# A change to a kernel

A Trainium2 kernel in Tile. Each change is traced through the code before it is run; then its result is given, and at the end why.

## The inputs

From the reference program:

~~~python
kernel_name = 'mk_perceiver_d1_seqx_r8_b6b185'
~~~

The reference program's inputs, by name, type and shape:

~~~text
x: float32 [16, 32, 512]
ctx_4096: float32 [16, 512, 512]
L0_xattn_W_lin1: float32 [64, 256]
L0_xattn_b_lin1: float32 [64]
L0_xattn_W_lin2: float32 [64, 256]
L0_xattn_b_lin2: float32 [64]
L0_xattn_W_conv1: float32 [32, 64]
L0_xattn_W_conv2: float32 [64, 64]
L0_xattn_W_conv3: float32 [32, 128]
L0_attn_norm_w: float32 [512]
L0_attn_in_proj_w: float32 [18560, 512]
L0_attn_conv_w: float32 [10240, 4]
L0_attn_conv_b: float32 [10240]
L0_attn_dt_bias: float32 [128]
L0_attn_A_log: float32 [128]
L0_attn_Dp: float32 [128]
L0_attn_gnorm_w: float32 [8192]
L0_attn_out_proj_w: float32 [512, 8192]
L0_ffn_w1q: float32 [1376, 128]
L0_ffn_a1: float32 [2, 512]
L0_ffn_b1: float32 [1376, 2]
L0_ffn_w3q: float32 [1376, 128]
L0_ffn_a3: float32 [2, 512]
L0_ffn_b3: float32 [1376, 2]
L0_ffn_w2q: float32 [512, 344]
L0_ffn_a2: float32 [2, 1376]
L0_ffn_b2: float32 [512, 2]
~~~

## The kernel

This version passes the check below. Parts that the changes do not touch are left out, as marked.

~~~python
from contextlib import ExitStack
import concourse.bass as bass
import concourse.tile as tile
from concourse import mybir
from concourse.masks import make_identity
from concourse._compat import with_exitstack
F32 = mybir.dt.float32
F16 = mybir.dt.float16
BF16 = mybir.dt.bfloat16
I32 = mybir.dt.int32
AF = mybir.ActivationFunctionType
ALU = mybir.AluOpType
AX = mybir.AxisListType
PSUM = bass.MemoryType.PSUM
DRAM = bass.MemoryType.DRAM
P = 128
B = 16
C = 32
D = 512
NBG = 4
M = 4
K = 10
NG = 12
NGRP = -(-D // NG)
NB = 3
QB = NB * K
NJ = NG // NB
NI = NJ * 4
CB = 3
CW = CB * NG * K
CN = CB * NG
BITS = 10
EPS = 1e-5
KR = 10
BIG = float(1 << 24)
SM = 1.0 / float(32.0 ** 0.5)
H_M, G_M, SEQ = 128, 8, 32
D_INNER = 8192
NT = D_INNER // P
TG = NT // G_M
HT = 86
NHT = 16
LR = 18
LEAD = 6
PREP = (49, 46, 42)
SPARE = 3
@with_exitstack
def kernel_body(ctx: ExitStack, tc: tile.TileContext, I, out):
    nc = tc.nc
    const = ctx.enter_context(tc.tile_pool(name="const", bufs=1))
    dram = ctx.enter_context(tc.tile_pool(name="dram", bufs=1, space=DRAM))
    id32 = const.tile([P, P], F32, name="id32")
    make_identity(nc, id32)
    ones = const.tile([P, P], F32, name="ones")
    nc.vector.memset(ones, 1.0)
    xt = const.tile([P, NBG, D], F32, name="xt")
    def rstd_steps(pool, dst, var, k, key):
        t = pool.tile([P, k], F32, tag="rs_t", name=f"rst_{key}")
        nc.vector.tensor_scalar(t, var, EPS, None, ALU.add)
        s = pool.tile([P, k], F32, tag="rs_s", name=f"rss_{key}")
        nc.scalar.activation(s, t, AF.Ln)
        r = pool.tile([P, k], F32, tag="rs_r", name=f"rsr_{key}")
        nc.scalar.activation(r, s, AF.Exp, scale=-0.5)
        yield
        h = pool.tile([P, k], F32, tag="rs_h", name=f"rsh_{key}")
# ... lines 66 to 69 left out
    def rstd(*args):
        for _ in rstd_steps(*args):
            pass
    def layernorm_steps(pool, dst, src, key):
        st = pool.tile([P, 6], F32, tag="ln_st", name=f"lnst_{key}")
        nc.vector.bn_stats(st, src)
        yield
        mv = pool.tile([P, 2], F32, tag="ln_mv", name=f"lnmv_{key}")
        nc.vector.bn_aggr(mv, st)
        r = pool.tile([P, 1], F32, tag="ln_r", name=f"lnr_{key}")
        yield from rstd_steps(pool, r, mv[:, 1:2], 1, key)
        nc.vector.tensor_scalar(dst, src, mv[:, 0:1], r, ALU.subtract, ALU.mult)
    def layernorm(*args):
        for _ in layernorm_steps(*args):
            pass
    U = const.tile([P, NBG, D], F32, name="U")
    def scan_input(pool, sq, q):
        u = U[:, q]
        yield from layernorm_steps(pool, u, xt[:, q], f"s{q}")
        nc.vector.tensor_tensor(xt[:, q], xt[:, q], u, ALU.add)
        ms = pool.tile([P, 1], F32, tag="ms", name=f"ms{q}")
        nc.scalar.activation(sq, u, AF.Square, accum_out=ms)
        yield
        nc.vector.tensor_scalar(ms, ms, 1.0 / D, None, ALU.mult)
        r = pool.tile([P, 1], F32, tag="msr", name=f"msr{q}")
        yield from rstd_steps(pool, r, ms, 1, f"ms{q}")
        nc.vector.tensor_scalar(u, u, r, None, ALU.mult)
        yield
# ... lines 98 to 100 left out
    late = ctx.enter_context(tc.tile_pool(name="late", bufs=1))
# ... lines 102 to 106 left out
class LowRank:
    def __init__(self, nc, tc, const, I):
        self.nc, self.tc, self.I = nc, tc, I
        self.weights = {
            n: const.tile([P, w], BF16, name=f"lb{n}") for n, w in (("1", HT * NHT), ("3", HT * NHT), ("2", D))
        }
        self.values = {n: const.tile([P, D], BF16, name=f"lv{n}") for n in ("1", "3", "2")}
        self.of = [const.tile([LR, 3], F32, name=f"lof{k}") for k in range(2)]
    def masks(self, pool):
        nc = self.nc
        t = pool.tile([LR, 3, 3], F32, name="lmask")
# ... lines 118 to 130 left out
    def split(self, pool, dst, src, of, key):
        nc = self.nc
        n = src.shape[-1]
        for k in range(3):
            p = pool.tile([LR, n], BF16, tag="lp", name=f"lp{key}_{k}")
            nc.vector.tensor_copy(p, src)
            if k < 2:
                nc.vector.tensor_tensor(src, src, p, ALU.subtract)
            if k == 0:
                nc.vector.tensor_scalar(dst, p, of[:, 0:1], None, ALU.mult)
            else:
                nc.vector.scalar_tensor_tensor(dst, p, of[:, k:k + 1], dst, ALU.mult, ALU.add)
    def load(self, pool, width=344):
# ... lines 144 to 147 left out
        for n, t in self.weights.items():
            for c in range(0, t.shape[-1], width):
                cols = slice(c, min(c + width, t.shape[-1]))
                w = pool.tile([LR, width], F32, tag="lw", name=f"lw{n}_{c}")[:, :cols.stop - c]
# ... lines 152 to 155 left out
def node_orders(nc, pool, tmp, ps, X, idx, id32, nid, own, others):
    NX = 3 * B
    N = 4 * B
    mn = pool.tile([NX, 1], F32, name="mn")
    nc.vector.tensor_reduce(mn, X, AX.X, ALU.min)
    mx = pool.tile([NX, 1], F32, name="mx")
    nc.vector.tensor_reduce(mx, X, AX.X, ALU.max)
    rng = pool.tile([NX, 1], F32, name="rng")
    nc.vector.tensor_tensor(rng, mx, mn, ALU.subtract)
    nc.vector.tensor_scalar(rng, rng, 1e-6, None, ALU.add)
    rc = pool.tile([NX, 1], F32, name="rc")
    nc.vector.reciprocal(rc, rng)
    nrng = pool.tile([NX, 1], F32, name="nrng")
    nc.vector.tensor_scalar(nrng, rng, -1.0, None, ALU.mult)
    q0 = pool.tile([NX, 1], F32, name="q0")
    nc.vector.tensor_scalar(q0, rc, float(2 ** BITS - 1), None, ALU.mult)
    top = pool.tile([NX, 1], F32, name="top")
    nc.vector.memset(top, float(2 ** BITS - 1))
    rem = pool.tile([NX, 1], F32, name="rem")
    nc.scalar.activation(rem, q0, AF.Identity, bias=top, scale=nrng)
    scale = pool.tile([NX, 1], F32, name="scale")
    nc.scalar.activation(scale, rem, AF.Identity, bias=q0, scale=rc)
    v = pool.tile([NX, D], F32, name="v")
    nc.vector.tensor_scalar(v, X, mn, scale, ALU.subtract, ALU.mult)
    vi = pool.tile([NX, D], I32, name="vi")
    nc.vector.tensor_copy(vi, v)
    vf = pool.tile([NX, D], F32, name="vf")
    nc.vector.tensor_copy(vf, vi)
    over = pool.tile([NX, D], F32, name="over")
# ... lines 185 to 187 left out
    pt = ps.tile([P, 4, NX], F32, tag="pt", name="pt", bufs=1)
    for c in range(4):
        nc.tensor.transpose(pt[:, c, :], vf[:, c * P:(c + 1) * P], id32[:NX, :NX])
    Q = pool.tile([P, 3, 4, B], I32, name="Q")
# ... lines 192 to 195 left out
    def new(key, n=2 * N):
        made.append(tmp.tile([P, n], I32, tag=key, name=f"{key}_{len(made)}"))
        return made[-1]
    def spread(dst, src):
        for s, mask in ((16, 0x030000FF), (8, 0x0300F00F), (4, 0x030C30C3), (2, 0x09249249)):
            sp = new("sp", 6 * N)[:, :src.shape[-1]]
            nc.vector.scalar_tensor_tensor(sp, src, s, src, ALU.logical_shift_left, ALU.bitwise_or)
            nc.vector.tensor_scalar(dst, sp, mask, None, ALU.bitwise_and)
            src = dst
    def parts(key, j):
        hi = pool.tile([P, 2 * N], I32, name=f"hi{j}")
        nc.vector.tensor_scalar(hi, key, 15, None, ALU.logical_shift_right)
        lo = pool.tile([P, 2 * N], I32, name=f"lo{j}")
# ... lines 209 to 211 left out
        for nm, src, scale in (("KH", hi, float(1 << 26)), ("KL", lo, 1.0)):
            t = pool.tile([P, 4, 2, B], F32, name=f"{nm}{j}")
# ... lines 214 to 219 left out
    def rows(keys, j, copy):
        R = 2 * B
        at = slice(R * j, R * j + R)
        made = []
        for nm, src in zip("hl", keys):
            pr = ps.tile([R, D], F32, tag="pr", name=f"pr{nm}{j}", bufs=2)
# ... lines 226 to 230 left out
            made.append((pr, pool.tile([R, 3, D], BF16, name=f"r{nm}{j}")))
# ... lines 232 to 244 left out
    S = pool.tile([P, 3, N], I32, name="S")
    spread(S.rearrange("p a n -> p (a n)"), q3.rearrange("p a n -> p (a n)"))
    key = pool.tile([P, 2, N], I32, name="key0")
# ... lines 248 to 255 left out
    for _ in rows(parts(key.rearrange("p j n -> p (j n)"), 0), 0, nc.scalar.copy):
        pass
    yield
    H = [pool.tile([P, 2, N], I32, name=f"H{i}") for i in range(3)]
# ... lines 260 to 264 left out
    def every_bit(i, k):
        m = new(f"m{i}")
        nc.vector.tensor_scalar(m, flat[i], 31 - k, 31, ALU.logical_shift_left, ALU.arith_shift_right)
        return m
    def below(i, w, k):
        nc.vector.scalar_tensor_tensor(flat[i], w, (1 << k) - 1, flat[i], ALU.bitwise_and, ALU.bitwise_xor)
    def both(key, a, b, op):
        t = new(key)
        nc.vector.tensor_tensor(t, a, b, op)
        return t
# ... lines 275 to 299 left out
    XX = pool.tile([P, 3, 2 * N], I32, name="XX")
# ... lines 301 to 306 left out
    key = pool.tile([P, 2 * N], I32, name="key1")
# ... lines 308 to 312 left out
def graph_part(nc, tc, cx, I, dram, id32, ones, xt, F0, layernorm_steps, rstd_steps, scan_input):
    cx.enter_context(tc.manual_schedule())
    gc = cx.enter_context(tc.tile_pool(name="gconst", bufs=1))
    keep = cx.enter_context(tc.tile_pool(name="gkeep", bufs=1))
    own = dram.tile([M * B, KR, D], BF16, name="own")
    others = dram.tile([M * B, KR, D], BF16, name="others")
    start = ExitStack()
    kp = start.enter_context(tc.tile_pool(name="keys", bufs=1))
    kt = start.enter_context(tc.tile_pool(name="keys_tmp", bufs=2))
    wp = start.enter_context(tc.tile_pool(name="wprep", bufs=1))
    kps = start.enter_context(tc.tile_pool(name="start_ps", bufs=1, space=PSUM))
    X = kp.tile([3 * B, D], F32, name="X")
    nc.sync.dma_start(out=X, in_=I["coords"])
    def load_x(g):
        nc.sync.dma_start(out=xt[:, g], in_=I["x"][g * P:(g + 1) * P])
    load_x(0)
    loaded = {}
    for L, co in ((1, 32), (2, 64)):
        for n, shape in (("wlA", [64, P]), ("wlC", [64, P]), ("wcT", [64, co]), ("bl", [64, 1])):
            t = wp.tile(shape, F32, name=f"{n}{L}")
            nc.sync.dma_start(out=t, in_=I[f"{n}{L}"])
            loaded[n, L] = t
    for dst, v, at in ((own, -1.0, (0, 4)), (others, 1.0, (2, 7))):
        t = kp.tile([M * B, D], BF16, name=f"sign{at[0]}")
# ... lines 337 to 339 left out
    idx = kp.tile([P, 2, 4, B], I32, name="idx")
    nc.gpsimd.iota(idx, pattern=[[0, 2], [P, 4], [0, B]], base=0, channel_multiplier=1)
    def zero(t):
        dims = " ".join("abcd"[:len(t.shape) - 1])
        nc.gpsimd.memset(t.rearrange(f"p {dims} -> p ({dims})").bitcast(F32), 0.0)
    layers = []
    for L, co in ((1, 32), (2, 64)):
        WA = [gc.tile([P, 4, 4, co], BF16, name=f"WA{L}_{k}") for k in range(3)]
        WC = gc.tile([P, co // 32, P], F32, name=f"WC{L}")
        for t in (*WA, WC):
            zero(t)
        layers.append((L, co, co // 32, WA, WC, gc.tile([P, 1], F32, name=f"HB{L}")))
    KS = []
    for k in range(2):
        kl = keep.tile([P, M, D], BF16, name=f"kl{k}")
        kr = keep.tile([P, D], BF16, name=f"kr{k}")
# ... lines 356 to 358 left out
    DD = [keep.tile([P, 4, CW + 8], F16, name=f"DD{k}") for k in range(3)]
    DX = [keep.tile([P, 4, 4, CW], F16, name=f"DX{k}") for k in range(3)]
    EN = [keep.tile([P, NI, 32], F32, name=f"EN{k}") for k in range(2)]
    rank = keep.tile([P, 4, M, B], F32, name="rank")
    F1 = [keep.tile([P, D], F32, name=f"F1_{g}") for g in range(NBG)]
    W3 = gc.tile([P, 4, P], F32, name="W3")
# ... lines 365 to 370 left out
    it2 = gc.tile([P, D], F16, name="it2")
    nc.gpsimd.iota(it2, pattern=[[2, D]], base=-(D - 1), channel_multiplier=0, allow_small_or_imprecise_dtypes=True)
    NQ = NG * K
    mL = gc.tile([P, 4, 32], BF16, name="mL")
    mR = gc.tile([P, NI * QB], BF16, name="mR")
# ... lines 376 to 380 left out
        t4 = t.rearrange("p i (n k) -> p i n k", k=K)
# ... lines 382 to 392 left out
    idb = gc.tile([P, P], BF16, name="idb")
    nc.scalar.copy(idb, id32)
    nid = kp.tile([P, P], BF16, name="nid")
    nc.scalar.mul(nid, id32, -1.0)
    orders = node_orders(nc, kp, kt, kps, X, idx, id32, nid, own, others)
    def weights(L, co, npair, WA, WC, HB):
        wa, wc, wt, bl = (loaded[n, L] for n in ("wlA", "wlC", "wcT", "bl"))
        pw = kps.tile([P, 4, co], F32, tag="w", name=f"pw{L}", bufs=2)
# ... lines 401 to 406 left out
        pc = kps.tile([P, co], F32, tag="w", name=f"pc{L}", bufs=2)
# ... lines 408 to 428 left out
        wt4 = wp.tile([64, P], F32, name=f"wtr{L}")
# ... lines 430 to 432 left out
        pb = kps.tile([P, 1], F32, tag="w", name=f"pb{L}", bufs=2)
        nc.tensor.matmul(pb, lhsT=wt4, rhs=bl, start=True, stop=True)
        nc.scalar.copy(HB, pb)
    sgn = keep.tile([P, D], BF16, name="sgn")
    def load_keys(b, methods):
        kl, kr = KS[b % 2]
        for m in methods:
            nc.sync.dma_start(out=kr[32 * m:32 * m + KR], in_=others[m * B + b])
            nc.sync.dma_start(out=kl[32 * m:32 * m + KR, m], in_=own[m * B + b])
    def compare(t, b, c, m):
        kl, kr = KS[b % 2]
        nc.tensor.matmul(t, lhsT=kl[:, m, c * P:(c + 1) * P], rhs=kr, start=True, stop=True)
        nc.scalar.activation(sgn, t, AF.Sign, accum_out=rank[:, c, m, b:b + 1])
    ranked = [0]
    HALF = 8
    FIRST = 8 * HALF
    def ranks_of(b):
        return FIRST // 2 + HALF * (b + 1) if b < 4 else 4 * M * (b + 1)
# ... lines 451 to 472 left out
    for _ in first:
# ... lines 474 to 477 left out
    for _ in second:
        pass
    next(orders)
    def first_tile(n):
        return kps.tile([P, D], F32, tag="kd", name=f"kd{n}", bufs=3)
    for n in range(3 * HALF):
        rank_step(first_tile)
    for _ in orders:
        for _ in range(2):
# ... lines 487 to 490 left out
    id30 = gc.tile([P, QB], F32, name="id30")
# ... lines 492 to 494 left out
    smc = gc.tile([P, 1], F32, name="smc")
# ... lines 496 to 498 left out
    big = cx.enter_context(tc.tile_pool(name="gbig", bufs=1))
    wk = cx.enter_context(tc.tile_pool(name="gwk", bufs=2))
    sm = cx.enter_context(tc.tile_pool(name="gsm", bufs=3))
    ps_s = cx.enter_context(tc.tile_pool(name="gps_s", bufs=2, space=PSUM))
    ps_2 = cx.enter_context(tc.tile_pool(name="gps_2", bufs=2, space=PSUM))
    ps_1 = cx.enter_context(tc.tile_pool(name="gps_1", bufs=1, space=PSUM))
    def early_tile(n):
        if n % 2:
            return ps_s.tile([P, 512], F32, tag="s", name=f"kd{n}")
        return later_tile(n)
    def later_tile(n):
        return ps_1.tile([P, D], F32, tag="misc", bufs=2, name=f"kd{n}")
    KEPT = ()
    kept = {}
    transfers = []
    def prep(g, layer, early=False):
# ... lines 515 to 520 left out
        dC = dram.tile([P, D], F32, name=f"dC{key}")
        nc.sync.dma_start(out=dC, in_=src)
        pf = ps_1.tile([P, 4, P], F32, tag="misc", bufs=2, name=f"pf{key}")
        for c in range(4):
            nc.tensor.transpose(pf[:, c], src[:, c * P:(c + 1) * P], id32)
        FT = wk.tile([P, 4, P], F32, tag="FT", name=f"FT{key}", bufs=1)
        nc.scalar.copy(FT, pf)
        yield
        F3 = [wk.tile([P, 4, P], BF16, tag=f"F3_{k}", name=f"F3_{k}{key}", bufs=1) for k in range(3)]
# ... lines 530 to 535 left out
        def share():
            c16 = wk.tile([P, D], F16, tag="c16", name=f"c16{key}", bufs=1)
            nc.vector.tensor_copy(c16, src)
            yield
            c32 = wk.tile([P, D], F32, tag="c32", name=f"c32{key}", bufs=1)
# ... lines 541 to 543 left out
            hc = wk.tile([P, npair, D], F32, tag="hc", name=f"hc{key}")
            for pr in range(npair):
                ph = ps_1.tile([P, D], F32, tag="misc", bufs=2, name=f"ph{key}_{pr}")
# ... lines 547 to 553 left out
        crep = big.tile([P, 4, D], F32, tag="crep", name=f"crep{key}", bufs=2)
        later = []
        def centre(b):
            for m in range(M):
                r = 32 * b + 8 * m
                nc.sync.dma_start(
                    out=crep[r:r + 8], in_=dC[32 * b:32 * b + 32].rearrange("(h c) n -> c h n", h=4)
                )
# ... lines 562 to 564 left out
        def tick():
            for t in list(later):
                t[0] -= 1
                if t[0] <= 0:
                    later.remove(t)
                    t[1]()
        yield
        fs = big.tile([P, 4, D + 4], F32, tag="fs", name=f"fs{key}", bufs=2)
        pend = []
        def place():
# ... lines 575 to 583 left out
            so = wk.tile([P, D], F32, tag="so", name=f"so{key}_{b}", bufs=2)
            nc.scalar.copy(so, pp)
            dS = dram.tile([P, D], F32, name=f"dS{key}_{b}")
            def store():
                nc.sync.dma_start(out=dS, in_=so)
                if not early:
                    centre(b)
                later.append([3, spread])
            def spread():
                for m in range(M):
                    r = 32 * b + 8 * m
                    nc.sync.dma_start(
                        out=fs[r:r + 8, :, :D], in_=dS[32 * m:32 * m + 32].rearrange("(h c) n -> c h n", h=4)
                    )
            later.append([2, store])
        for b in range(4):
            while ranked[0] < ranks_of(4 * g + b):
                yield False
            pp = None
            for c in range(4):
                if c == 0:
                    pp = ps_1.tile([P, D], F32, tag="pp", name=f"pp{key}_{b}")
                if at_hand and len(pend) == 2:
                    place()
                    tick()
                    yield
                ohs = [
                    wk.tile([P, 2, D], BF16, tag="oh", name=f"oh{key}_{b}_{c}_{i}", bufs=4) for i in range(2)
                ]
                for i, oh in enumerate(ohs):
                    if at_hand:
                        transfers.append((oh, kept[g, b, c, i]))
                        continue
                    for j in range(2):
                        m = 2 * i + j
                        nc.vector.tensor_scalar(
                            oh[:, j], it2, rank[:, c, m, 4 * g + b:4 * g + b + 1], None, ALU.is_equal
                        )
                    if layer == 0 and g in KEPT:
                        kept[g, b, c, i] = dram.tile([P, 2, D], BF16, name=f"k{key}_{b}_{c}_{i}")
                        def keep_it(to=kept[g, b, c, i], oh=oh):
                            nc.scalar.dma_start(out=to, in_=oh)
                        later.append([1, keep_it])
                    if i == 0:
                        tick()
                        yield
                if pend and not at_hand:
                    place()
                pend.append((b, c, ohs, pp))
                tick()
                yield
# ... lines 635 to 647 left out
    def differences(at, gi):
        fs, crep, _ = made[keys[at]]
        slot, c0 = at_piece(at, gi)
# ... lines 651 to 653 left out
        n1 = min(first + NG, D)
        half = K // 2
        if first == 0:
            for n in range(half):
                k = n + half + 1
                cen = crep[:, :, n:n + 1]
                nc.gpsimd.tensor_tensor(
                    d[:, :, n - n0, :k], fs[:, :, :k], cen.to_broadcast([P, 4, k]), ALU.subtract
                )
                if k < K:
                    nc.gpsimd.tensor_tensor(
                        d[:, :, n - n0, k:], fs[:, :, k - 1:k].to_broadcast([P, 4, K - k]),
                        cen.to_broadcast([P, 4, K - k]), ALU.subtract,
                    )
        m0 = max(first, half)
        a = fs[:, :, m0 - half:n1 - half]
        win = bass.AP(a.tensor, a.offset, [*a.ap, (1, K)])
        nc.gpsimd.tensor_tensor(
            d[:, :, m0 - n0:n1 - n0], win,
            crep[:, :, m0:n1].unsqueeze(3).to_broadcast([P, 4, n1 - m0, K]), ALU.subtract,
        )
        begun = at * NGRP + gi
        if c0 == (CB - 1) * NQ or begun in (0, len(order) * NGRP - 1):
            cols = slice(NQ * (begun == CB - 1), NQ if begun == 0 else CW)
            for b in range(4):
                rb = slice(32 * b, 32 * b + 32)
                nc.sync.dma_start(out=DX[slot][rb, :, b, cols], in_=DD[slot][rb, :, cols])
    tails = []
    live = {}
    state = {}
    def begin(at):
        g, layer = order[at]
        L, co, npair, WA, WC, HB = layers[layer]
        key = keys[at]
        per = 4 // npair
        nst = -(-NGRP // per)
        mxo = wk.tile([P, npair, D], F32, tag="mxo", name=f"mxo{key}")
        stats = wk.tile([P, npair, nst, 6], F32, tag="stats", name=f"stats{key}")
        state[at] = key, co, npair, WA, made[key][2], per, mxo, stats
    def at_piece(at, gi):
        p, r = divmod(at * NGRP + gi, CB)
        return p % 3, r * NQ
    def scores(at, gi):
        slot, c1 = at_piece(at, gi)
        d, dx = DD[slot], DX[slot]
        s = ps_s.tile([P, 512], F32, tag="s", name=f"s{at}_{gi}")[:, :NI * QB]
        nc.tensor.matmul(
            s, lhsT=mL.rearrange("p i q -> p (i q)"), rhs=mR, start=True, stop=False, skip_group_check=True
        )
        for j in range(NJ):
            c0 = c1 + j * QB
            for h in range(4):
                rh = slice(32 * h, 32 * h + 32)
                nc.tensor.matmul(
                    s[rh, j * 4 * QB:(j + 1) * 4 * QB].rearrange("p (b q) -> p b q", b=4),
                    lhsT=d[:, h, c0:c0 + 32], rhs=dx[:, h, :, c0:c0 + QB],
                    start=False, stop=(j == NJ - 1), skip_group_check=True,
                )
        live["s", at, gi] = s
    def greatest(at, gi):
        c = sm.tile([P, NI], BF16, tag="c", name=f"c{at}_{gi}")
        nc.vector.tensor_reduce(
            c, live["s", at, gi].rearrange("p (i q) -> p i q", q=QB), AX.X, ALU.max, negate=True
        )
        live["c", at, gi] = c
    def expo(at, gi):
        s, c = live.pop(("s", at, gi)), live.pop(("c", at, gi))
        nc.tensor.matmul(
            s, lhsT=idb, rhs=c.unsqueeze(2).to_broadcast([P, NI, QB]), start=False, stop=True,
            skip_group_check=True,
        )
        e = sm.tile([P, NI, QB], F32, tag="e1", name=f"e1{at}_{gi}", bufs=3)
        nc.scalar.activation(e, s.rearrange("p (i q) -> p i q", q=QB), AF.Exp, scale=smc)
        live["e1", at, gi] = e
    def sums(at, gi):
        e = live.pop(("e1", at, gi))
        z = sm.tile([P, NI], F32, tag="z", name=f"z{at}_{gi}")
        nc.vector.tensor_reduce(z, e, AX.X, ALU.add)
        live["z", at, gi] = e, z
    def shares(at, gi):
        e, z = live.pop(("z", at, gi))
        rz = sm.tile([P, NI], F32, tag="rz", name=f"rz{at}_{gi}")
        nc.vector.reciprocal(rz, z)
        en = EN[(at * NGRP + gi) % 2]
        nc.gpsimd.tensor_tensor(en[:, :, :QB], e, rz.unsqueeze(2).to_broadcast([P, NI, QB]), ALU.mult)
    def turn(at, gi):
        e = sm.tile([P, NI, 32], F32, tag="e2", name=f"e2{at}_{gi}", bufs=2)
        en = EN[(at * NGRP + gi) % 2]
        nc.vector.transpose(e.rearrange("p i q -> p (i q)"), en.rearrange("p i q -> p (i q)"))
        live["e2", at, gi] = e
    def mapped(at, gi):
        key, co, npair, WA = state[at][:4]
        slot, c1 = at_piece(at, gi)
        d = DD[slot]
        us = sm.tile([P, NJ, 4 * co], F32, tag="us", name=f"us{at}_{gi}", bufs=4)
        u = None
        nj = NJ // npair
        for j in range(NJ):
            c0 = c1 + j * QB
            jj = j % nj
            if jj == 0:
                u = ps_2.tile([P, nj, 4 * co], F32, tag="u", name=f"u{at}_{gi}_{j}")
            for k in range(3):
                for h in range(4):
                    rh = slice(32 * h, 32 * h + 32)
                    nc.tensor.matmul(
                        u[rh, jj], lhsT=d[:, h, c0:c0 + 32], rhs=WA[k][:, h].rearrange("p b o -> p (b o)"),
                        start=(jj == 0 and k == 0), stop=(k == 2), skip_group_check=True,
                    )
            if jj == nj - 1:
                nc.scalar.copy(us[:, j - jj:j + 1], u)
        live["us", at, gi] = us
    def outputs(at, gi):
        key, co, npair, WA, hc, per = state[at][:6]
        us, e = live.pop(("us", at, gi)), live.pop(("e2", at, gi))
        slot = gi % per
        if slot == 0:
            live["h", at] = ps_1.tile([P, npair, per * NQ], F32, tag="h", name=f"h{at}_{gi}")
            if npair == 1:
                f0 = gi * NG
                nn = min(f0 + per * NG, D) - f0
                nc.tensor.matmul(
                    live["h", at][:, 0, :nn * K].rearrange("p (n j) -> p n j", j=K), lhsT=id32,
                    rhs=hc[:, 0, f0:f0 + nn].unsqueeze(2).to_broadcast([P, nn, K]), start=True, stop=False,
                    skip_group_check=True,
                )
        h = live["h", at]
        for j in range(NJ):
            for b in range(4):
                pr, r = divmod(b * co, P)
                q0 = slot * NQ + j * QB
                nc.tensor.matmul(
                    h[r:r + co, pr, q0:q0 + QB], lhsT=us[:, j, b * co:(b + 1) * co],
                    rhs=e[:, 4 * j + b, :QB], start=npair > 1, stop=True, skip_group_check=True,
                )
        if slot == per - 1 or gi == NGRP - 1:
            live["full", at, gi] = h
    def reduce(at, gi):
        key, co, npair, WA, hc, per, mxo, stats = state[at]
        h = live.pop(("full", at, gi), None)
        if h is None:
            return
        f0 = (gi - gi % per) * NG
        nn = min((gi + 1) * NG, D) - f0
        hs = h[:, :, :nn * K].rearrange("p r (n j) -> p r n j", j=K)
        if layers[order[at][1]][0] == 2:
            t = sm.tile([P, npair, per * NG, K], F32, tag="hs", name=f"hs{at}_{gi}", bufs=1)
            nc.vector.tensor_tensor(
                t[:, :, :nn], hs, hc[:, :, f0:f0 + nn].unsqueeze(3).to_broadcast([P, npair, nn, K]), ALU.add,
            )
            hs = t[:, :, :nn]
        def greatest_of():
            nc.vector.tensor_reduce(mxo[:, :, f0:f0 + nn], hs, AX.X, ALU.max)
        def moments(pr):
            nc.vector.bn_stats(stats[:, pr, gi // per], hs[:, pr].rearrange("p n j -> p (n j)"))
        if npair == 1:
            greatest_of()
            moments(0)
        else:
            moments(0)
            live["rest", at] = lambda: (greatest_of(), moments(1))
        if gi == NGRP - 1:
            rest(at, gi)
            tails.append(end(at))
    def rest(at, gi):
        if ("rest", at) in live:
            live.pop(("rest", at))()
    def end(at):
# ... lines 822 to 824 left out
        for pr in range(npair):
            mv = sm.tile([P, 2], F32, tag="mv", name=f"mv{key}_{pr}")
            nc.vector.bn_aggr(mv, stats[:, pr].rearrange("p k s -> p (k s)"))
            r = sm.tile([P, 1], F32, tag="hr", name=f"hr{key}_{pr}")
            yield from rstd_steps(sm, r, mv[:, 1:2], 1, f"h{key}_{pr}")
            dst = F1[g] if layer == 0 else wk.tile([P, D], F32, tag=f"F2_{pr}", name=f"F2_{key}_{pr}", bufs=1)
            yield from lrelu_norm(dst, mxo[:, pr], mv[:, 0:1], r, f"{key}_{pr}")
            res.append(dst)
        if layer == 1:
            yield from finish(g, res)
    def lrelu_norm(dst, src, mean, r, key):
        t = wk.tile([P, D], F32, tag="lr", name=f"lr{key}", bufs=1)
        nc.vector.tensor_scalar(t, src, mean, r, ALU.subtract, ALU.mult)
        yield
        nc.vector.scalar_tensor_tensor(dst, t, 0.2, t, ALU.mult, ALU.max)
        yield
    def junk(q):
        return wk.tile([P, D], F32, tag="h3", name=f"usq{q}", bufs=1)
    def finish(g, F2):
        p3 = ps_1.tile([P, D], F32, tag="misc", bufs=2, name=f"p3_{g}")
        for j, f in enumerate((F0[:, g], F1[g], *F2)):
            nc.tensor.matmul(p3, lhsT=W3[:, j], rhs=f, start=(j == 0), stop=(j == 3))
        h3 = wk.tile([P, D], F32, tag="h3", name=f"h3_{g}", bufs=1)
        nc.scalar.copy(h3, p3)
        yield
        n3 = wk.tile([P, D], F32, tag="n3", name=f"n3_{g}", bufs=1)
        yield from layernorm_steps(sm, n3, h3, f"f{g}")
        yield
        nc.vector.scalar_tensor_tensor(n3, n3, 0.2, n3, ALU.mult, ALU.max)
        yield
        nc.vector.tensor_tensor(xt[:, g], xt[:, g], n3, ALU.add)
    made = {}
    order = [(0, 0), (1, 0), (0, 1), (2, 0), (1, 1), (3, 0), (2, 1), (3, 1)]
    keys = [f"{layers[layer][0]}_{g}" for g, layer in order]
    first = prep(*order[0], early=True)
    for _ in range(4):
        next(first)
    for _ in first:
        if ranked[0] < FIRST:
# ... lines 864 to 870 left out
    def at_hand(at):
        g, layer = order[at]
        return layer == 1 and g in KEPT
    def steps(at, gi):
        if tails:
            if next(tails[0], tails) is tails:
                tails.pop(0)
            if at + 1 >= len(order) or not at_hand(at + 1):
                return
        if at + 1 >= len(order):
            return
        if at + 1 not in ahead:
            if at > 0 and gi < 4 and not at_hand(at + 1):
                return
            g, layer = order[at + 1]
            ahead[at + 1] = [prep(g, layer), PREP[layer + at_hand(at + 1)]]
        a = ahead[at + 1]
        for _ in range(2 if a[1] > NGRP - LEAD - SPARE - gi else 1):
            if next(a[0], None) is False:
                break
            a[1] -= 1
    def wanted(at):
        return ranks_of(4 * min(NBG, 1 + sum(layer == 0 for _, layer in order[:at + 1])) - 1)
    ahead = {}
    blocks = [(at, gi) for at in range(len(order)) for gi in range(NGRP)]
    for it in range(len(blocks) + 5):
        def do(step, lag):
            if 0 <= it - lag < len(blocks):
                step(*blocks[it - lag])
        at, gi = blocks[it] if it < len(blocks) else (len(order), 0)
        if gi == 0 and it < len(blocks):
            begin(at)
        do(expo, 1)
        for oh, of in transfers:
# ... lines 905 to 913 left out
        do(mapped, 0)
        do(sums, 1)
        if at + 1 == len(order) and gi == 4:
            tails.extend(scan_input(sm, junk(q), q) for q in range(NBG - 1))
        steps(at, gi)
        do(shares, 1)
        if ranked[0] < wanted(at) and (at == 0 or gi % 2):
            rank_step(later_tile)
        do(outputs, 3)
        if at == 0 and gi < 8:
            rank_step(later_tile)
        if it + LEAD < len(blocks):
# ... lines 926 to 929 left out
            differences(to, g2)
    for t in (*tails, scan_input(sm, junk(NBG - 1), NBG - 1)):
        for _ in t:
            pass
def scan_part(nc, tc, cx, I, id32, ones, xt, u, rstd, lows):
    sc = cx.enter_context(tc.tile_pool(name="sconst", bufs=1))
    wk = cx.enter_context(tc.tile_pool(name="swk", bufs=2))
    sm = cx.enter_context(tc.tile_pool(name="ssm", bufs=3))
    wpool = cx.enter_context(tc.tile_pool(name="sw", bufs=4))
    ps_p = cx.enter_context(tc.tile_pool(name="sps_p", bufs=2, space=PSUM))
    ps_m = cx.enter_context(tc.tile_pool(name="sps_m", bufs=2, space=PSUM))
    ps_y = cx.enter_context(tc.tile_pool(name="sps_y", bufs=2, space=PSUM))
    ps_o = cx.enter_context(tc.tile_pool(name="sps_o", bufs=2, space=PSUM))
    def load(name, shape):
        t = sc.tile(shape, F32, name=f"t_{name}")
        nc.sync.dma_start(out=t, in_=I[name])
        return t
    nw = load("norm_w", [P, 4])
    cw = load("conv_w", [P, 80, 4])
# ... lines 949 to 951 left out
    def bcast(name):
        t = sc.tile([P, H_M], F32, name=f"t_{name}")
        nc.sync.dma_start(out=t, in_=I[name].partition_broadcast(P))
        return t
    dtb = bcast("dt_bias")
    al = bcast("A_log")
    le = sc.tile([P, P], F32, name="le")
    gt = sc.tile([P, P], F32, name="gt")
    for t, base, cmul, op, b2, c2, s2 in ((le, 0, -1, ALU.is_ge, 0, 1, -32), (gt, 0, 1, ALU.is_gt, 31, -1, 32)):
        nc.gpsimd.memset(t, 1.0)
        nc.gpsimd.affine_select(
            out=t, in_=t, compare_op=op, fill=0.0, base=base, pattern=[[-cmul, P]], channel_multiplier=cmul
        )
        nc.gpsimd.affine_select(
            out=t, in_=t, compare_op=ALU.is_ge, fill=0.0, base=b2, pattern=[[s2, 4], [0, 32]], channel_multiplier=c2
        )
    lei = sc.tile([P, SEQ], F32, name="lei")
    nc.vector.tensor_tensor(lei, le[:, :SEQ], le[:, SEQ:2 * SEQ], ALU.add)
    for b in (2, 3):
        nc.vector.tensor_tensor(lei, lei, le[:, b * SEQ:(b + 1) * SEQ], ALU.add)
    hT = sc.tile([P, 4, D], F32, name="hT")
    for q in range(4):
        pt = ps_m.tile([P, 4, P], F32, tag="m", name=f"pt{q}")
# ... lines 975 to 979 left out
    def project(t, tag):
        w = wpool.tile([P, 4, P], F32, tag="win", name=f"win{tag}", bufs=6)
        nc.sync.dma_start(out=w, in_=I["in_proj"][t])
        pp = ps_p.tile([P, D], F32, tag="p", name=f"pp{tag}")
        for k in range(4):
            nc.tensor.matmul(pp, lhsT=w[:, k], rhs=hT[:, k], start=(k == 0), stop=(k == 3))
        return pp
    def convolve_steps(dst, t, tag):
        pp = project(NT + t, f"c{tag}")
        y = wk.tile([P, B, SEQ], F32, tag="cy", name=f"cy{tag}", bufs=3)
# ... lines 990 to 994 left out
        for sh in (1, 2, 3):
            nc.vector.scalar_tensor_tensor(
                y[:, :, sh:], pv[:, :, :SEQ - sh], cw[:, t, 3 - sh:4 - sh], y[:, :, sh:], ALU.mult, ALU.add
            )
        nc.scalar.activation(dst, y.rearrange("p b s -> p (b s)"), AF.Silu)
    def convolve(*args):
        for _ in convolve_steps(*args):
            pass
    wdt = wpool.tile([P, 4, P], F32, tag="win", name="wdt", bufs=6)
    nc.sync.dma_start(out=wdt, in_=I["in_proj"][2 * NT + 16])
    pd = ps_m.tile([P, 4, H_M], F32, tag="m", name="pd")
# ... lines 1006 to 1010 left out
    dt = sc.tile([P, 4, H_M], F32, name="dt")
    dA = sc.tile([P, 4, H_M], F32, name="dA")
    with tc.tile_pool(name="soft", bufs=1) as sp:
        xd = sp.tile([P, 4, H_M], F32, name="xd")
        nc.vector.tensor_tensor(xd, pd, dtb.unsqueeze(1).to_broadcast([P, 4, H_M]), ALU.add)
        ab = sp.tile([P, 4, H_M], F32, name="ab")
        nc.scalar.activation(ab, xd, AF.Abs)
        e = sp.tile([P, 4, H_M], F32, name="e")
        nc.scalar.activation(e, ab, AF.Exp, scale=-1.0)
        s = sp.tile([P, 4, H_M], F32, name="s")
        nc.vector.tensor_scalar(s, e, 2.0, None, ALU.add)
        nc.vector.reciprocal(s, s)
        nc.vector.tensor_tensor(s, s, e, ALU.mult)
        s2 = sp.tile([P, 4, H_M], F32, name="s2")
        nc.vector.tensor_tensor(s2, s, s, ALU.mult)
        acc = sp.tile([P, 4, H_M], F32, name="acc")
        nc.vector.tensor_scalar(acc, s2, 2.0 / 17.0, None, ALU.mult)
        for n in range(15, 2, -2):
            nc.vector.scalar_tensor_tensor(acc, acc, 2.0 / n, s2, ALU.add, ALU.mult)
        nc.vector.scalar_tensor_tensor(acc, acc, 2.0, s, ALU.add, ALU.mult)
        nc.vector.scalar_tensor_tensor(dt, xd, 0.0, acc, ALU.max, ALU.add)
        ea = sp.tile([P, H_M], F32, name="ea")
        nc.scalar.activation(ea, al, AF.Exp)
# ... lines 1034 to 1036 left out
    CB = sc.tile([P, G_M, 4, P], F32, name="CB")
    with tc.tile_pool(name="bc", bufs=2) as bp:
        for g in range(G_M):
            Bg = bp.tile([P, D], F32, tag="Bg", name=f"Bg{g}")
            convolve(Bg, NT + g, f"B{g}")
            Cg = bp.tile([P, D], F32, tag="Cg", name=f"Cg{g}")
            convolve(Cg, NT + G_M + g, f"C{g}")
            pc = ps_m.tile([P, 4, P], F32, tag="m", name=f"pcb{g}")
            for q in range(4):
                tq = slice(q * P, (q + 1) * P)
                nc.tensor.matmul(pc[:, q], lhsT=Bg[:, tq], rhs=Cg[:, tq], start=True, stop=True)
            nc.vector.tensor_tensor(CB[:, g], pc, le.unsqueeze(1).to_broadcast([P, 4, P]), ALU.mult)
    low = cx.enter_context(tc.tile_pool(name="low", bufs=2))
    parts = lows.load(low)
    big = cx.enter_context(tc.tile_pool(name="sbig", bufs=2))
    cx.enter_context(tc.manual_schedule())
    made = {}
    def gate(g, i):
        if i == 0:
            made[g] = [big.tile([P, TG, D], F32, tag=n, name=f"{n}{g}") for n in ("gs", "hid")]
        pg = project(g * TG + i, f"g{g * TG + i}")
        nc.scalar.activation(made[g][0][:, i], pg, AF.Silu)
    def current(g, i):
        t = g * TG + i
        yield from convolve_steps(made[g][1][:, i], t, f"h{t}")
        if g > 0:
            next(parts, None)
    def decays(h):
        da = sm.tile([P, 4, 4, SEQ], F32, tag="da", name=f"da{h}", bufs=2)
        nc.gpsimd.tensor_tensor(
            da, lei.unsqueeze(1).unsqueeze(1).to_broadcast([P, 4, 4, SEQ]),
            dA[:, :, h:h + 4].rearrange("p q h -> p h q").unsqueeze(3).to_broadcast([P, 4, 4, SEQ]), ALU.mult,
        )
        pl = ps_m.tile([P, 4, 4, SEQ], F32, tag="m", name=f"pl{h}")
        nc.tensor.matmul(
            pl.rearrange("p h q i -> p (h q i)"), lhsT=gt, rhs=da.rearrange("p h q i -> p (h q i)"),
            start=True, stop=True,
        )
        ed = sm.tile([P, 4, 4, SEQ], F32, tag="ed", name=f"ed{h}", bufs=2)
        nc.scalar.activation(ed, pl, AF.Exp)
        return ed
    decay = {}
    def ahead(h):
        if h < H_M:
            decay[h] = decays(h)
    class Mix:
        def __init__(self, g):
            self.g = g
            self.gs, self.hid = made.pop(g)
            self.ssq = wk.tile([P, D], F32, tag="ssq", name=f"ssq{g}")
            self.wo = []
            self.pairs = []
            self.sums = None
        def turn(self, i):
            t = self.g * TG + i
            pt = ps_m.tile([P, 4, P], F32, tag="m", name=f"pht{t}")
            for q in range(4):
# ... lines 1094 to 1096 left out
            hd = sm.tile([P, 4, 2, 64], F32, tag="hd", name=f"hd{t}", bufs=2)
# ... lines 1098 to 1101 left out
            els = []
            h0 = 4 * (t // 2)
            for j in range(2):
                el = sm.tile([P, 4, P], F32, tag="el", name=f"el{2 * t + j}", bufs=3)
                nc.vector.tensor_tensor(
                    el.rearrange("p q (b i) -> p q b i", b=4),
                    decay[h0][:, 2 * (i % 2) + j].unsqueeze(2).to_broadcast([P, 4, 4, SEQ]),
                    CB[:, self.g].rearrange("p q (b i) -> p q b i", b=4), ALU.mult,
                )
                els.append(el)
            if i % 2:
                decay.pop(h0)
            self.now = hd, els
            w = wpool.tile([P, D], F32, tag="wo", name=f"wo{t}", bufs=TG + 2)
            nc.sync.dma_start(out=w, in_=I["out_proj"][t])
            self.wo.append(w)
        def outputs(self, i):
            t = self.g * TG + i
            hd, els = self.now
            py = ps_y.tile([P, 4, P], F32, tag="y", name=f"py{t}")
            for q in range(4):
                for j in range(2):
                    nc.tensor.matmul(
                        py[64 * j:64 * j + 64, q], lhsT=hd[:, q, j], rhs=els[j][:, q], start=True, stop=True
                    )
            self.py = py
        def gated(self, i):
            t = self.g * TG + i
            gs, hid, ssq = self.gs, self.hid, self.ssq
            pyf = self.py.rearrange("p q t -> p (q t)")
            nc.vector.scalar_tensor_tensor(hid[:, i], hid[:, i], dpc[:, t:t + 1], pyf, ALU.mult, ALU.add)
            nc.vector.tensor_tensor(gs[:, i], gs[:, i], hid[:, i], ALU.mult)
            if i == 0:
                nc.scalar.activation(ssq, gs[:, i], AF.Square)
            else:
                sq = wk.tile([P, D], F32, tag="sq", name=f"sq{t}")
                nc.scalar.activation(sq, gs[:, i], AF.Square)
                nc.gpsimd.tensor_tensor(ssq, ssq, sq, ALU.add)
            nc.scalar.activation(gs[:, i], gs[:, i], AF.Copy, scale=gnw[:, t:t + 1])
        def closing(self):
            return close(self.g, self.gs, self.ssq, self.wo, self.pairs)
    def root(g, ssq):
        pn = ps_y.tile([P, 4], F32, tag="y", name=f"pn{g}")
        for q in range(4):
            nc.tensor.matmul(pn[:, q:q + 1], lhsT=ssq[:, q * P:(q + 1) * P], rhs=ones[:, 0:1], start=True, stop=True)
        mean = sm.tile([P, 4], F32, tag="gm", name=f"gm{g}")
        nc.vector.tensor_scalar(mean, pn, 1.0 / (TG * P), None, ALU.mult)
        rs = sm.tile([P, 4], F32, tag="gr", name=f"gr{g}")
        rstd(sm, rs, mean, 4, f"gn{g}")
        return rs
    def close(g, gs, ssq, wo, pairs):
        for q in range(4):
            po = ps_o.tile([P, D], F32, tag="o", name=f"po{g}_{q}")
            for i in range(TG):
                nc.tensor.matmul(
                    po, lhsT=gs[:, i, q * P:(q + 1) * P], rhs=wo[i], start=(i == 0), stop=(i == TG - 1)
                )
                if i == TG // 2 - 1:
                    yield
            if q == 0:
                rs = root(g, ssq)
            nc.vector.scalar_tensor_tensor(xt[:, q], po, rs[:, q:q + 1], xt[:, q], ALU.mult, ALU.add)
            yield
    def end_of(c):
        for _ in c or ():
            pass
    for i in range(TG):
        gate(0, i)
        end_of(current(0, i))
    ahead(0)
    last = None
    for g in range(G_M):
        mix = Mix(g)
        conv = None
        for i in range(TG):
            if g + 1 < G_M:
                gate(g + 1, i)
            end_of(conv)
            conv = None
            if i:
                mix.gated(i - 1)
            mix.turn(i)
            if g + 1 < G_M:
                conv = current(g + 1, i)
                next(conv)
            else:
                next(last, None)
            mix.outputs(i)
        end_of(conv)
        mix.gated(TG - 1)
        end_of(last)
        last = mix.closing()
        if g + 2 != G_M:
            end_of(last)
            last = None
def ffn_part(nc, tc, cx, I, id32, xt, layernorm, lows, out):
    fc = cx.enter_context(tc.tile_pool(name="fconst", bufs=1))
    wk = cx.enter_context(tc.tile_pool(name="fwk", bufs=2))
    sm = cx.enter_context(tc.tile_pool(name="fsm", bufs=3))
    ps = cx.enter_context(tc.tile_pool(name="fps", bufs=2, space=PSUM))
    ps1 = cx.enter_context(tc.tile_pool(name="fps1", bufs=1, space=PSUM))
    NH = HT * NHT
# ... lines 1204 to 1207 left out
    ):
        w[name] = fc.tile(shape, F32, name=f"f_{name}")
        nc.sync.dma_start(out=w[name], in_=I[name])
        if name[0] == "a":
            t = fc.tile([shape[0], shape[1], LR], F32, name=f"f_{name}r")
# ... lines 1213 to 1217 left out
    v = fc.tile([P, 4, D], F32, name="v")
    for q in range(4):
        layernorm(sm, v[:, q], xt[:, q], f"ff{q}")
    vT = fc.tile([P, 4, D], F32, name="vT")
    for k in range(4):
        pt = ps.tile([P, 4, P], F32, tag="t", name=f"fpt{k}")
        for q in range(4):
            nc.tensor.transpose(pt[:, q], v[:, q, k * P:(k + 1) * P], id32)
        nc.scalar.copy(vT[:, k], pt.rearrange("p q t -> p (q t)"))
    vs = fc.tile([P, D], F32, name="vs")
    nc.vector.tensor_tensor(vs, vT[:, 0], vT[:, 1], ALU.add)
    for k in (2, 3):
        nc.vector.tensor_tensor(vs, vs, vT[:, k], ALU.add)
    def lower(n, pa):
        t = fc.tile([LR, D], F32, name=f"low{n}")
        nc.vector.tensor_scalar(t, pa, 0.5, None, ALU.mult)
        lows.split(wk, lows.values[n][:LR], t, lows.of[0], f"v{n}")
    for n in ("1", "3"):
        pa = ps1.tile([LR, D], F32, tag="lo", name=f"pa{n}")
# ... lines 1237 to 1239 left out
    gsum = fc.tile([HT, 4, D], F32, name="gsum")
    pa2 = ps1.tile([LR, D], F32, tag="lo2", name="pa2")
    half = []
    def first(t):
        pp = {}
        for n in ("1", "3"):
            pp[n] = ps.tile([HT, D], F32, tag=f"p{n}", name=f"fp{n}_{t}")
            nc.tensor.matmul(pp[n], lhsT=w[f"w{n}T"][:, t * HT:(t + 1) * HT], rhs=vs, start=True, stop=False)
        half.append(pp)
    first(0)
    for t in range(NHT):
        if t + 1 < NHT:
            first(t + 1)
        pp = half.pop(0)
        for n in ("1", "3"):
            nc.tensor.matmul(
                pp[n], lhsT=lows.weights[n][:, t * HT:(t + 1) * HT], rhs=lows.values[n], start=False, stop=True
            )
        sg = wk.tile([HT, D], F32, tag="sg", name=f"sg{t}")
        nc.scalar.activation(sg, pp["1"], AF.Silu)
        r = t % 4
        gt = gsum[:, r] if t < 4 else wk.tile([HT, D], F32, tag="gt", name=f"gt{t}")
        nc.vector.tensor_tensor(gt, sg, pp["3"], ALU.mult)
        nc.tensor.matmul(pa2, lhsT=w["a2T"][:, t], rhs=gt, start=(t == 0), stop=(t == NHT - 1))
        if t >= 4:
            nc.vector.tensor_tensor(gsum[:, r], gsum[:, r], gt, ALU.add)
    lower("2", pa2)
    for q in range(4):
        tq = slice(q * P, (q + 1) * P)
        po = ps.tile([P, D], F32, tag="t", name=f"fpo{q}")
        for r in range(4):
            nc.tensor.matmul(po, lhsT=gsum[:, r, tq], rhs=w["w2T"][:, r], start=(r == 0), stop=False)
        nc.tensor.matmul(po, lhsT=lows.values["2"][:, tq], rhs=lows.weights["2"], start=False, stop=True)
        o = wk.tile([P, D], F32, tag="fo", name=f"fo{q}")
        nc.vector.tensor_tensor(o, po, xt[:, q], ALU.add)
        nc.sync.dma_start(out=out[tq, :], in_=o)
def _layouts(x, ctx_4096, **w):
# ... lines 1277 to 1282 left out
        at = [perm.index(m) for m in range(M)]
# ... lines 1284 to 1304 left out
    a["b2T"] = w["ffn_b2"].T
    return {k: np.ascontiguousarray(v) for k, v in a.items()}
def kernel(**inputs):
    import concourse.bacc as bacc
# ... lines 1309 to 1311 left out
    aps = {
        k: nc.dram_tensor(f"in_{k}", v.shape, mybir.dt.from_np(v.dtype), kind="ExternalInput").ap()
        for k, v in arrays.items()
    }
    out = nc.dram_tensor("out", (B * C, D), F32, kind="ExternalOutput").ap()
    with tile.TileContext(nc) as tc:
        kernel_body(tc, aps, out)
    r = run_bass_kernel_spmd(nc, [{f"in_{k}": v for k, v in arrays.items()}], core_ids=[0])
    return r.results[0]["out"].reshape(B, C, D)
~~~

## The check

Each version is built for the chip and then run in the instruction-level simulator with its race detector on. The run must end, and the outputs must be finite and agree with the reference within bounds. A version can fail by a data race, a semaphore race, a deadlock, NaN or inf, wrong values, a read of memory that it has not written, or a refusal by the build. The simulator fills memory that was never written with NaN and refuses most reads of bytes that still belong to an earlier tile. Tile gives a tile its slot at its first write; tiles of one tag take their slots in the order in which the code first writes them, while other ready work may be reordered; a deadlock over slots is found when the kernel is built.

## Change 1, to the kernel above

~~~diff
--- before.py
+++ after.py
@@ -1062,7 +1062,7 @@
         if g > 0:
             next(parts, None)
     def decays(h):
-        da = sm.tile([P, 4, 4, SEQ], F32, tag="da", name=f"da{h}", bufs=2)
+        da = sm.tile([P, 4, 4, SEQ], F32, tag="da", name=f"da{h}", bufs=1)
         nc.gpsimd.tensor_tensor(
             da, lei.unsqueeze(1).unsqueeze(1).to_broadcast([P, 4, 4, SEQ]),
             dA[:, :, h:h + 4].rearrange("p q h -> p h q").unsqueeze(3).to_broadcast([P, 4, 4, SEQ]), ALU.mult,
@@ -1102,7 +1102,7 @@
             els = []
             h0 = 4 * (t // 2)
             for j in range(2):
-                el = sm.tile([P, 4, P], F32, tag="el", name=f"el{2 * t + j}", bufs=3)
+                el = sm.tile([P, 4, P], F32, tag="el", name=f"el{2 * t + j}", bufs=2)
                 nc.vector.tensor_tensor(
                     el.rearrange("p q (b i) -> p q b i", b=4),
                     decay[h0][:, 2 * (i % 2) + j].unsqueeze(2).to_broadcast([P, 4, 4, SEQ]),
@@ -1112,7 +1112,7 @@
             if i % 2:
                 decay.pop(h0)
             self.now = hd, els
-            w = wpool.tile([P, D], F32, tag="wo", name=f"wo{t}", bufs=TG + 2)
+            w = wpool.tile([P, D], F32, tag="wo", name=f"wo{t}", bufs=TG)
             nc.sync.dma_start(out=w, in_=I["out_proj"][t])
             self.wo.append(w)
         def outputs(self, i):
@@ -1138,8 +1138,18 @@
                 nc.scalar.activation(sq, gs[:, i], AF.Square)
                 nc.gpsimd.tensor_tensor(ssq, ssq, sq, ALU.add)
             nc.scalar.activation(gs[:, i], gs[:, i], AF.Copy, scale=gnw[:, t:t + 1])
+        def summed(self, i):
+            if self.g + 2 >= G_M:
+                return
+            if self.sums is None and i % 2 == 0 and i:
+                self.sums = operands(self.g, i // 2 - 1, self.gs, self.wo)
+            if self.sums:
+                got = next(self.sums)
+                if got:
+                    self.pairs.append(got)
+                    self.sums = None
         def closing(self):
-            return close(self.g, self.gs, self.ssq, self.wo, self.pairs)
+            return (close_by_seven if self.g + 2 < G_M else close)(self.g, self.gs, self.ssq, self.wo, self.pairs)
     def root(g, ssq):
         pn = ps_y.tile([P, 4], F32, tag="y", name=f"pn{g}")
         for q in range(4):
@@ -1149,6 +1159,63 @@
         rs = sm.tile([P, 4], F32, tag="gr", name=f"gr{g}")
         rstd(sm, rs, mean, 4, f"gn{g}")
         return rs
+    HN = D // 2
+    def tokens(gs, i, r):
+        return gs[:, i].rearrange("p (a r t) -> p r a t", a=2, r=2)[:, r]
+    def operands(g, p, gs, wo):
+        i0, i1 = 2 * p, 2 * p + 1
+        a11, a21, a12, a22 = (tokens(gs, i, r) for i in (i0, i1) for r in (0, 1))
+        S = sm.tile([P, 3, 2, P], F32, tag="osum", name=f"osum{g}_{p}", bufs=TG // 2)
+        s1, s2, s4 = (S[:, k] for k in range(3))
+        b11, b12, b21, b22 = (w[:, k * HN:(k + 1) * HN] for w in (wo[i0], wo[i1]) for k in (0, 1))
+        T = sm.tile([P, 3, HN], F32, tag="wsum", name=f"wsum{g}_{p}", bufs=TG // 2)
+        t1, t2, t4 = (T[:, k] for k in range(3))
+        nc.vector.tensor_tensor(t1, b12, b11, ALU.subtract)
+        nc.vector.tensor_tensor(t2, b22, t1, ALU.subtract)
+        nc.vector.tensor_tensor(b12, b22, b12, ALU.subtract)
+        nc.vector.tensor_tensor(t4, b21, t2, ALU.subtract)
+        yield
+        nc.vector.tensor_tensor(s1, a21, a22, ALU.add)
+        nc.vector.tensor_tensor(s2, s1, a11, ALU.subtract)
+        nc.vector.tensor_tensor(a21, a11, a21, ALU.subtract)
+        nc.vector.tensor_tensor(s4, a12, s2, ALU.subtract)
+        yield [(a11, b11), (a12, b21), (s4, b22), (a22, t4), (s1, t1), (s2, t2), (a21, b12)]
+    def close_by_seven(g, gs, ssq, wo, pairs):
+        acc = []
+        for h in range(2):
+            banks = [
+                pool.tile([P, 2, HN], F32, tag=tag, name=f"po{g}_{h}_{tag}{k}")
+                for pool, tag in (((ps_p, "p"), (ps_m, "m")), ((ps_o, "o"), (ps_y, "y")))[h]
+                for k in range(2)
+            ]
+            acc = [banks[k // 2][:, k % 2] for k in range(7)]
+            for p, products in enumerate(pairs):
+                for k, (x, y) in enumerate(products):
+                    nc.tensor.matmul(
+                        acc[k], lhsT=x[:, h], rhs=y, start=(p == 0 and k % 2 == 0), stop=(p == TG // 2 - 1),
+                        skip_group_check=True,
+                    )
+                yield
+            if h == 0:
+                rs = root(g, ssq)
+            p1, p2, p3, p4, p5, p6, p7 = acc
+            t0, t1 = (wk.tile([P, D], F32, tag="sq", name=f"ou{g}_{h}_{k}") for k in range(2))
+            u2, u3, c = t0[:, :HN], t0[:, HN:], t1[:, :HN]
+            def add_to(q, half, v):
+                x = xt[:, 2 * h + q, half * HN:(half + 1) * HN]
+                nc.vector.scalar_tensor_tensor(x, v, rs[:, 2 * h + q:2 * h + q + 1], x, ALU.mult, ALU.add)
+            nc.scalar.copy(c, p1)
+            nc.vector.tensor_tensor(u2, c, p6, ALU.add)
+            nc.vector.tensor_tensor(c, c, p2, ALU.add)
+            add_to(0, 0, c)
+            nc.vector.tensor_tensor(u3, u2, p7, ALU.add)
+            nc.vector.tensor_tensor(u2, u2, p5, ALU.add)
+            nc.vector.tensor_tensor(u2, u2, p3, ALU.add)
+            add_to(0, 1, u2)
+            nc.vector.tensor_tensor(c, u3, p4, ALU.add)
+            add_to(1, 0, c)
+            nc.vector.tensor_tensor(u3, u3, p5, ALU.add)
+            add_to(1, 1, u3)
     def close(g, gs, ssq, wo, pairs):
         for q in range(4):
             po = ps_o.tile([P, D], F32, tag="o", name=f"po{g}_{q}")
@@ -1186,9 +1253,12 @@
                 next(conv)
             else:
                 next(last, None)
+            mix.summed(i)
             mix.outputs(i)
         end_of(conv)
         mix.gated(TG - 1)
+        for _ in range(2):
+            mix.summed(TG)
         end_of(last)
         last = mix.closing()
         if g + 2 != G_M:
~~~

### Trace

**1. The diff, hunk by hunk.**
- `decays`: tag `da` (pool `sm`) drops from 2 slots to 1.
- `turn`: tag `el` drops from 3 slots to 2.
- `turn`: tag `wo` (pool `wpool`) drops from TG+2 = 10 slots to TG = 8.
- `Mix`: new `summed`; `closing` now picks `close_by_seven` when g+2 < 8, so for g = 0..5.
- New `tokens`, `operands`, `close_by_seven`: tags `osum` and `wsum` (4 slots each), PSUM tags `p`, `m`, `o`, `y`, and tag `sq` for `ou` tiles. `gs` and `wo` are partly overwritten.
- Main loop: `mix.summed(i)` before `mix.outputs(i)`, and two `mix.summed(TG)` after the last `gated`.

**2. `da` with one slot.** GpSimd writes `da`, and the only reader is the matmul into `pl` in the same call. The next `decays` comes later in the code, so its write waits for a matmul that is already issued. The exponentials live in `ed`, still 2 slots. Only overlap is lost.

**3. `el` with two slots.** `turn(i)` writes both `els`; `outputs(i)` reads `els[j][:, q]`. The loop calls `outputs(i)` before `turn(i+1)`, and `summed(i)` between them does not touch `els`. Two slots suffice.

**4. `wo` with eight slots: can a load wait for ever?** For g ≤ 5, `end_of(last)` runs the whole closing before the next group's `turn(0)`, so all eight tiles have had their last read by then. For g = 6, `last` stays open and is advanced once per i of group 7. At g = 7, i = 0, the DMA into `wo56` needs the slot of group 6's `wo[0]`. That tile is last read at q = 3; `close` yields twice per q, so this read comes in the 7th `next(last, None)`, at i = 6. The load therefore waits on matmuls that stand later in the code.

Does any of those matmuls need something queued behind the load on the sync engine? In group 7 neither `gate` nor `current` runs (`if g + 1 < G_M`), so the later printed sync DMAs are only `wo57`..`wo63`, and group 6's closing reads none of them. `turn` is partly left out. The ten-slot code already makes this forward wait at i = 2, where `wo58` needs the same slot 0, and it passes. The move from i = 2 to i = 0 adds no edge back.

**5. The trips of `summed`.** At i = 0, `and i` stops it. At i = 1 the parity stops it. At i = 2, `gated(1)` has run in this trip, and `operands(g, 0)` uses `gs[:, 0]`, `gs[:, 1]`, `wo[0]`, `wo[1]`; the first `next` yields None. At i = 3 the second `next` yields the list, which is appended, and `sums` becomes None. i = 4, 5 give p = 1 and i = 6, 7 give p = 2. After `gated(7)`, `summed(8)` starts p = 3 and its second call finishes it. `pairs` holds 4 entries, matching `stop=(p == TG // 2 - 1)`. For g = 6 and 7 `summed` returns at once, so `close` sees unmodified operands.

**6. Do the in-place writes spoil a value needed later?** `b12` is read by `t1 = b12 - b11` before `b12 = b22 - b12`, and afterwards serves only product 7. `a21` is read by `s1 = a21 + a22` before `a21 = a11 - a21`, likewise. `ssq` squares `gs[:, i]` inside `gated(i)`, and the scaling Copy also precedes. These are overlaps inside tiles, which Tile tracks. Input and output of each in-place op coincide exactly, with no shifted overlap.

**7. The algebra.** The unpacking gives a11 = (i0, r0), a21 = (i0, r1), a12 = (i1, r0), a22 = (i1, r1); b11, b12 are halves of `wo[i0]` and b21, b22 of `wo[i1]`.
- s2 = a21+a22−a11; s4 = a12−s2; t2 = b22−b12+b11; t4 = b21−t2, which is the negated usual term.
- p1+p2 = a11b11 + a12b21: block (0,0).
- p1+p6+p5+p3: block (0,1), the usual seven-product identity.
- p1+p6+p7+p4: block (1,0); the plus fits the negated t4.
- p1+p6+p7+p5: block (1,1).

In `"p (a r t) -> p r a t"` the token is 256a + 128r + t, so its block of 128 is 2a + r. `x[:, h]` picks a = h, and `add_to` uses `xt[:, 2 * h + q]` with q as r. The indices agree. The arithmetic is fp32, so extra rounding is small.

**8. The accumulation bits.** Each bank tile is [128, 2, 256] fp32 = 2048 bytes, one bank; products 0/1, 2/3, 4/5 share banks and 6 is alone. At p = 0 the even k starts and clears the bank; the odd k follows without start, finds clear bits and overwrites. No later start hits that bank. The Trainium skill's PSUM page names this idiom: first flag only on the first matmul in the bank, other groups on disjoint columns, with matmuls completing in program order.

**9. PSUM slots and collisions.** h = 0 takes both `p` and both `m` banks; h = 1 takes both `o` and both `y`. The group's convolutions have ended by `end_of(conv)`, and the last `py` is read by `gated(7)`. `pn` takes a `y` slot in `root` before the h = 1 matmuls and is read by `mean`, earlier in the code. No slot waits on a later release.

ScalarE reads p1 (bank 0); VectorE reads p2 in that bank only after `u2`, which needs `c` from the copy. PE's h = 1 work uses other banks. Each VectorE add that reads a product has one PSUM input and one SBUF input, which is legal.

**10. New SBUF tiles.** `t1` is first written by `nc.scalar.copy(c, p1)` and `t0` by the `u2` add; both halves of `t0` are written before being read, and the unused half of `t1` is never read. `sq` has 2 slots and h = 0 finishes with both in code order before h = 1. `osum`/`wsum` need 4 each per group and are freed by that group's closing. `rs` is set at h = 0 and has 3 slots.

**11. Space, per partition.** Added: 4·3072 + 4·3072 = 24576 bytes. Removed: 2048 + 2048 + 4096 = 8192. Net +16384. A sum:
- const and low-rank tiles: 27072
- `sconst`, with 832 for the unseen conv bias, `gnw`, `dpc`: 32992
- `swk`: 14336
- `ssm`: 14336 + 24576 + 576 = 39488
- `sw`: 12288 + 16384 = 28672
- `low`, with `lw`, `lp` and `lmask`: 4288
- `sbig`: 65536

The total is 212384 against 224 − 16 = about 208 KiB, or about 212,800, so about 400 bytes remain. Some declarations are left out (kernel_body, load), so the figure is an estimate; it fits on what is printed, narrowly.

**12. Weighing.** No ordering, bit-state, algebra or slot fault was found. The riskiest new access is the odd product's first write without start, closed by `start=(p == 0 and k % 2 == 0)` with the even product issued just before. The remaining doubt is the thin SBUF margin, which would show as a build refusal. The forecast is a pass.

Verdict before the run: it passes the check (chance of passing: 83 in 100).

### Result

The version passed the check. It also gave the right result on a Trainium2 chip.

## Why change 1 passed

A near version deadlocked:

~~~text
DeadlockException: Deadlock detected!
Tile wo56_45127 (needed by I-45128, InstDMACopy from kernel.py::1116) is waiting for a slot of tag 'wo' of pool 'sw' (bufs=8); all of that tag's slots are held by wo48_44680, wo49_44733, wo50_44782, wo51_44843, wo52_44896, wo53_44957, wo54_45010, wo55_45071.
Tile pht57_45153 (needed by I-45154, InstMatmult from kernel.py::1094) is waiting for a slot of tag 'm' of pool 'sps_m' (bufs=2); all of that tag's slots are held by po6_0_m0_45131, po6_0_m1_45132.
If the tiles on a line above must be live at the same time, raise bufs= for their tag or give some of them another tag.
  line 1372, in kernel: with tile.TileContext(nc) as tc:
~~~

From that version to this one:

~~~diff
--- before.py
+++ after.py
@@ -1140,4 +1140,6 @@
             nc.scalar.activation(gs[:, i], gs[:, i], AF.Copy, scale=gnw[:, t:t + 1])
         def summed(self, i):
+            if self.g + 2 >= G_M:
+                return
             if self.sums is None and i % 2 == 0 and i:
                 self.sums = operands(self.g, i // 2 - 1, self.gs, self.wo)
@@ -1148,5 +1150,5 @@
                     self.sums = None
         def closing(self):
-            return close(self.g, self.gs, self.ssq, self.wo, self.pairs)
+            return (close_by_seven if self.g + 2 < G_M else close)(self.g, self.gs, self.ssq, self.wo, self.pairs)
     def root(g, ssq):
         pn = ps_y.tile([P, 4], F32, tag="y", name=f"pn{g}")
@@ -1179,10 +1181,10 @@
         nc.vector.tensor_tensor(s4, a12, s2, ALU.subtract)
         yield [(a11, b11), (a12, b21), (s4, b22), (a22, t4), (s1, t1), (s2, t2), (a21, b12)]
-    def close(g, gs, ssq, wo, pairs):
+    def close_by_seven(g, gs, ssq, wo, pairs):
         acc = []
         for h in range(2):
             banks = [
                 pool.tile([P, 2, HN], F32, tag=tag, name=f"po{g}_{h}_{tag}{k}")
-                for pool, tag in (((ps_p, "p"), (ps_m, "m")), ((ps_o, "o"), (ps_y, "y")))[h if g + 1 < G_M else 1]
+                for pool, tag in (((ps_p, "p"), (ps_m, "m")), ((ps_o, "o"), (ps_y, "y")))[h]
                 for k in range(2)
             ]
@@ -1215,4 +1217,17 @@
             nc.vector.tensor_tensor(u3, u3, p5, ALU.add)
             add_to(1, 1, u3)
+    def close(g, gs, ssq, wo, pairs):
+        for q in range(4):
+            po = ps_o.tile([P, D], F32, tag="o", name=f"po{g}_{q}")
+            for i in range(TG):
+                nc.tensor.matmul(
+                    po, lhsT=gs[:, i, q * P:(q + 1) * P], rhs=wo[i], start=(i == 0), stop=(i == TG - 1)
+                )
+                if i == TG // 2 - 1:
+                    yield
+            if q == 0:
+                rs = root(g, ssq)
+            nc.vector.scalar_tensor_tensor(xt[:, q], po, rs[:, q:q + 1], xt[:, q], ALU.mult, ALU.add)
+            yield
     def end_of(c):
         for _ in c or ():
~~~

The place most easily broken is group 7, where group 6's closing is advanced one step per trip by `next(last, None)`, between one `turn` and the next. Each `turn` needs a slot of tag `m` for `pht`, and `m` has two.

In the near version group 6 closed by seven. With `[h if g + 1 < G_M else 1]` its h = 0 took both `p` and both `m` banks at i = 0. They are freed only by the adds after the fourth product set, in the fifth `next`, at i = 4. `turn(1)` comes earlier in the code. The message shows this: `pht57` waits for `m`, held by `po6_0_m0` and `po6_0_m1`. Their remaining matmuls stand behind `pht57`'s on TensorE, so neither proceeds. `wo56` also waits: `wo48` is read again at h = 1.

Here `close_by_seven if self.g + 2 < G_M else close` gives groups 6 and 7 the old `close`, whose accumulators use only tag `o`. Group 6 holds no `m` slot across a `turn`. Groups 0 to 5 are drained by `end_of(last)` before the next `Mix`. `wo56` still waits, until the seventh `next` at i = 6, but nothing group 6 needs waits on it.

The rule, from the message and code: a slot must not be held for work queued behind its next claimant.

The trace in hindsight. The forecast was right. Step 4 decided the `wo` question: `wo[0]` is last read in the seventh `next`, at i = 6, and no group 6 matmul needs the waiting load. Steps 1 and 5 put the seven-product closing in groups 0 to 5 only. Step 9 checked `p` and `m` there, but never named the risk the guard removes: an open group 6 closing holding both `m` banks while `turn(1)` asks for one.

Recounted, step 11 stands: 24576 added, 8192 removed, total 212384, about 400 bytes below about 212,800. It rested partly on left-out declarations; the successful build settles that doubt, and the agreeing outputs settle the algebra and accumulation flags.

To carry over. When a closing step that spans several yields is given more PSUM tags, list which tags it holds at each yield and check that no code run between those yields needs a slot of a tag whose slots are all held. A closing drained at once and one interleaved with the next group need separate checks.
